# A change to a kernel

A Trainium2 kernel in raw Bass. Each change is traced through the code before it is run; then its result is given, and at the end why.

## The inputs

From the reference program:

~~~python
kernel_name = 'mk_metaformer_d1_conv_nhwc128_5be36a'
~~~

The reference program's inputs, by name, type and shape:

~~~text
x: float32 [1, 512, 512, 128]
L0_conv_Wa1: float32 [128, 16]
L0_conv_ba1: float32 [16]
L0_conv_Wa2: float32 [128, 16]
L0_conv_ba2: float32 [16]
L0_conv_Wb1: float32 [128, 16]
L0_conv_bb1: float32 [16]
L0_conv_Wb2: float32 [128, 16]
L0_conv_bb2: float32 [16]
L0_conv_ln2_g: float32 [16]
L0_conv_ln2_b: float32 [16]
L0_conv_Wg: float32 [128, 128]
L0_conv_bg: float32 [128]
L0_conv_Wz: float32 [16, 128]
L0_conv_bz: float32 [128]
L0_ffn_gate_w: float32 [64, 128]
L0_ffn_gate_b: float32 [64]
L0_ffn_weight1: float32 [64, 129, 512]
L0_ffn_weight2: float32 [64, 513, 128]
~~~

## The kernel

This version passes the check below. Parts that the changes do not touch are left out, as marked.

~~~python
import math
from contextlib import ExitStack
import concourse.bass as bass
from concourse import mybir
F32 = mybir.dt.float32
I32 = mybir.dt.int32
U32 = mybir.dt.uint32
ALU = mybir.AluOpType
ACT = mybir.ActivationFunctionType
AX = mybir.AxisListType
P = 128
CZ = 128
C = 16
E = 64
HID = 512
K = 8
EPS_C = 1e-6
EPS_T = 1e-5
RSQRT_MAGIC = 0x5F3759DF
ROOT_CZ = math.sqrt(CZ)
SEED = 0x5F1FFFF9
ROOT_GAIN = 0.76283453
ROOT_A = (-2.0 * 1.68908173, 1.68908173 ** 2 + 0.69757253 ** 2)
ROOT_B = (-2.0 * 0.35966216, 0.35966216 ** 2 + 0.97660152 ** 2)
ROOT_UNIT = 1.0 / (ROOT_CZ * ROOT_GAIN) ** 2
UNIT = 1.0 / ROOT_GAIN ** 2
GT = 8
HT = GT // 2
U1 = 16
U2 = 8
ZB = 4
SLAB = 256
NPRE = 19
NX1 = 8
NX = 4
CH1 = 13
CH2 = 12
CH3 = 12
def since(eng, sem, value):
    if not (isinstance(value, int) and value <= 0):
        eng.wait_ge(sem, value)
def build(nc, x, Wa1, ba1, Wa2, ba2, Wb1, bb1, Wb2, bb2, ln2_g, ln2_b, Wg, bg, Wz, bz,
          gate_w, gate_b, weight1, weight2, out):
    N = x.shape[1]
    LN = N.bit_length() - 1
    NBLK = N // P
    GB = N // GT
    NG = NBLK * GB
    LGB = GB.bit_length() - 1
    NSLAB = NBLK * (N // SLAB)
    SB = N // SLAB
    GS = SLAB // GT
    NZ = NSLAB * C
    NCH = NG
    NCHUNK = NG // U1
    KB = N // P
    NPAIR = NG // 2
    NW = 4 * C + CZ + E
    EG = 8
    EC = E // EG
    EH = EG // 4
# ... lines 62 to 64 left out
    aT_dram = nc.dram_tensor("aT_dram", (NBLK, C, P, KB, P), F32, kind="Internal").ap()
    gate_dram = nc.dram_tensor("gate_dram", (NG, P, GT, CZ), F32, kind="Internal").ap()
    w_z_dram = nc.dram_tensor("w_z_dram", (P, HT, CZ), F32, kind="Internal").ap()
    cand_dram = nc.dram_tensor("cand_dram", (P, NCH, K + 1), F32, kind="Internal").ap()
    place_dram = nc.dram_tensor("place_dram", (P, NCH, K), U32, kind="Internal").ap()
    place_cells = place_dram.rearrange("p n k -> (p n k)").unsqueeze(1)
    ctx = ExitStack()
    with ctx:
        def sb(name, shape, dt=F32):
            return ctx.enter_context(nc.sbuf_tensor(name, shape, dt))
        def sem(name):
            return ctx.enter_context(nc.semaphore(name))
# ... lines 77 to 82 left out
        ARENA = 15424
        arena = sb("arena", [P, ARENA])
        top = [0]
        def carve(*shape):
            n = math.prod(shape)
            v = arena[:, top[0]:top[0] + n]
            top[0] += n
            assert top[0] <= ARENA, top[0]
            names = [f"d{i}" for i in range(len(shape))]
            return v.rearrange(f"p ({' '.join(names)}) -> p {' '.join(names)}",
                               **{m: s for m, s in zip(names[1:], shape[1:])})
        x_in = carve(NX1, GT, CZ)
        xT1 = carve(2, HT * P)
        g_at = top[0]
# ... lines 97 to 101 left out
        tmp1 = carve(4, 2 * GT)
        norm1 = carve(2, 2, 2 * GT)
        top[0] = g_at
        w_raw = carve(NW)
# ... lines 106 to 185 left out
        before = carve(P)
# ... lines 187 to 191 left out
        psum = ctx.enter_context(nc.psum_tensor("psum", [P, 8, 512], F32))
# ... lines 193 to 199 left out
        pool_gate = sem("pool_gate")
        act_gate = sem("act_gate")
        dve_gate = sem("dve_gate")
        sp_gate = sem("sp_gate")
        x_loaded = [sem(f"x_loaded{i}") for i in range(NX1)]
        bn_done = sem("bn_done")
        chain1 = sem("chain1")
        norm_ready = sem("norm_ready")
        xn_low = sem("xn_low")
        xn_high = sem("xn_high")
        xn_own = sem("xn_own")
        xt_psum = sem("xt_psum")
        xt_ready = sem("xt_ready")
# ... lines 213 to 287 left out
        def valid(n, end=NG):
            return not isinstance(n, int) or 0 <= n < end
        def phase1(eng, body):
            body(0)
            body(1)
            with eng.Fori(2, NCHUNK) as r:
                body(r)
            body(NCHUNK)
            body(NCHUNK + 1)
        def phase2(eng, body):
            for rr in range(GS // U2):
                body(rr, 0, rr)
            for h in range(1, NSLAB):
                at = h * (GS // U2)
                with eng.Fori(at, at + GS // U2 - 1) as r:
                    body(r, h, None)
                body(at + GS // U2 - 1, h, GS // U2 - 1)
            body(NSLAB * GS // U2, NSLAB, 0)
        def group_at(n):
            return (n >> LGB) & (NBLK - 1), n & (GB - 1)
        def chunk_of(r, u, lag):
            return r if u >= lag else r - 1
        def z_cols(slab):
            return slice((slab % SB) * SLAB, (slab % SB + 1) * SLAB)
        def z_step(r, h, rr, u):
            if rr is not None:
                done = (r * U2 + u) // 2 + NPRE
                return (done, done // C, done % C) if done < NZ else None
            if h >= NSLAB - 1:
                return None
            return r * (U2 // 2) + u // 2 + NPRE, h + 1, (r - h * (GS // U2)) * (U2 // 2) + u // 2 + NPRE - C
        def zn_step(r, h, rr, u):
            if rr is None:
                return h, (r - h * (GS // U2)) * (U2 // ZB) + u // ZB + 2
            batch = (r * U2 + u) // ZB + 2
            return (batch // (GS // ZB), batch % (GS // ZB)) if batch < NG // ZB else None
        def turns(r, h, rr, u):
            return rr is None or (r * U2 + u) // ZB + 1 < NG // ZB
        def expert(ii, q):
            return (q & 1) * 32 + (q >> 1) * 16 + ii
        WEIGHT_DMAS = 5 + 4 + 1 + 2 + 1 + 1 + 3 * GT
        @block.sync
        def _(sp):
# ... lines 331 to 340 left out
            def body1(r):
                for u in range(U1):
                    n = r * U1 + u
                    if valid(n):
                        since(sp, xt_psum, 2 * (n - NX1) + 2)
                        sp.sem_inc(sp_gate, 1)
                        sp.dma_start(x_in[:, u % NX1], x_groups[group_at(n)]).then_inc(x_loaded[u % NX1], 16)
                    m, v = n - 10, (u - 10) % U1
                    if valid(m):
                        sp.wait_ge(g_ready, 2 * m + 2)
                        sp.sem_inc(sp_gate, 1)
                        sp.dma_start(gate_dram[m], g_out[:, v % 4]).then_inc(g_stored[v % 4], 16)
                    rm, w = chunk_of(r, u, 8), (u - 8) % U1
                    if w in (5, 7, 9, 11) and valid(rm - 1, NCHUNK):
                        q = (w - 5) // 2
                        sp.wait_ge(at_out_ready, 4 * (rm - 1) + q + 1)
                        sp.sem_inc(sp_gate, 1)
                        blk, kb = ((rm - 1) >> 2) & (NBLK - 1), (rm - 1) & (KB - 1)
                        sp.dma_start(aT_dram[blk, HT * q:HT * (q + 1), :, kb, :].rearrange("c k i -> k c i"),
                                     at_out).then_inc(aT_stored, 16)
# ... lines 361 to 366 left out
            def load_a(zi, slab, c):
                sp.dma_start(at_in[:, zi % 2], aT_dram[slab // SB, c]).then_inc(a_loaded[zi % 2], 16)
# ... lines 369 to 406 left out
            for s in range(2):
                sp.wait_ge(cand_stored[s], NG // 8 * 32)
            sp.wait_ge(ends, 4)
            sp.dma_start(cand_all, cand_dram).then_inc(cand_back, 16)
            for half in range(2):
                sp.dma_start(w1_last[half * E:(half + 1) * E], weight1[:, CZ, :]).then_inc(last_in, 16)
                sp.dma_start(w2_last[half * E:(half + 1) * E], weight2[:, HID, :]).then_inc(last_in, 16)
            sp.wait_ge(mine_ready, 1)
            sp.dma_start(pair[0:E, 1], mine[E:2 * E]).then_inc(pair_in, 16)
            sp.wait_ge(send_ready, 1)
            sp.dma_start(got[E:2 * E], send[0:E, 1]).then_inc(got_in, 16)
            for c in range(EC):
                sp.wait_ge(h1_done, c + 1)
                for q in range(4):
                    e = expert(c * EH, q)
                    sp.dma_start(w_sb[:, e:e + EH].rearrange("p e (g o) -> p e g o", g=4),
                                 weight2[e:e + EH, 0:HID, :].rearrange("e (p g) o -> p e g o", g=4)
                                 ).then_inc(w2_in[c], 16)
        @block.gpsimd
        def _(pool):
            G = nc.gpsimd
            G.memset(ident[:, :], 0.0).then_inc(filled, 1)
            G.memset(blockmean, 1.0 / C).then_inc(filled, 1)
            G.memset(ones_row, 1.0 / CZ).then_inc(filled, 1)
            G.memset(neg_mean, -1.0 / CZ).then_inc(filled, 1)
            pool.wait_ge(filled, 4)
            G.affine_select(out=ident[:, :], in_=ident[:, :], compare_op=ALU.not_equal, fill=1.0,
                            base=0, pattern=[[-1, P]], channel_multiplier=1).then_inc(filled, 1)
            bm = blockmean.rearrange("p (j c) -> p j c", c=C)
            G.affine_select(out=bm, in_=bm, compare_op=ALU.is_ge, fill=0.0, base=0,
                            pattern=[[-C, GT], [0, C]], channel_multiplier=1).then_inc(filled, 1)
            pool.wait_ge(filled, 6)
            G.affine_select(out=bm, in_=bm, compare_op=ALU.is_ge, fill=0.0, base=C - 1,
                            pattern=[[C, GT], [0, C]], channel_multiplier=-1).then_inc(filled, 1)
            def body1(r):
                for u in range(U1):
                    n = r * U1 + u
                    if not valid(n):
                        continue
                    s, par, i = u % NX1, u // 2 % 2, u % 2 * GT
                    pool.wait_ge(norm_ready, r * (U1 // 2) + u // 2 + 1)
                    pool.sem_inc(pool_gate, 1)
                    for t in range(GT - 1):
                        norm = G.tensor_scalar(x_in[:, s, t], x_in[:, s, t], norm1[:, par, 0, i + t:i + t + 1],
                                               norm1[:, par, 1, i + t:i + t + 1], ALU.mult, ALU.add)
                        if t == HT - 1:
                            norm.then_inc(xn_low, 1)
                    norm.then_inc(xn_high, 1)
            phase1(pool, body1)
            pool.drain()
            pool.sem_inc(first_over, 1)
            pool.wait_ge(first_over, 5)
            def add_step(zi, slab, c, slot):
                par = slab % 2
                static = isinstance(c, int)
                if static and c == 0:
                    return
                if static and c == 1:
                    since(pool, zfin_done, slab * CH3)
                pool.wait_ge(z_ready, zi + 1)
                if not (static and c == 1):
                    pool.wait_ge(z_summed, 2 * (zi - slab) - 2)
                    pool.sem_inc(pool_gate, 1)
                    G.tensor_tensor(z_sum, z_sum, z[:, par, c, :], ALU.add).then_inc(z_summed, 1)
                    pool.wait_ge(z_squared, zi - slab)
                    pool.sem_inc(pool_gate, 1)
                    G.tensor_tensor(z_var, z_var, z_sq[:, slot], ALU.add).then_inc(z_summed, 1)
                else:
                    G.tensor_copy(z_sum, z[:, par, c, :]).then_inc(z_summed, 1)
                    pool.wait_ge(z_squared, zi - slab)
                    G.tensor_copy(z_var, z_sq[:, slot]).then_inc(z_summed, 1)
                if static and c == C - 1:
                    G.memset(z[:, par, 0, :], 0.0).then_inc(z_cleared, 1)
            def make_zn(slab, part, done):
                par = slab % 2
                at = bass.ds(part * (ZB * GT), ZB * GT) if not isinstance(part, int) else slice(part * ZB * GT, (part + 1) * ZB * GT)
                if isinstance(part, int) and part == 0:
                    pool.wait_ge(zfin_done, CH3 * (slab + 1))
                    pool.wait_ge(z_cleared, slab + 1)
                since(pool, znt_psum, done)
                pool.sem_inc(pool_gate, 1)
                G.tensor_tensor(zn.rearrange("p s c -> p c s"), z[:, par, :, at],
                                z_mean[:, at].unsqueeze(1).to_broadcast([P, C, ZB * GT]), ALU.subtract).then_inc(zn_half, 1)
                pool.wait_ge(zn_half, done + 1)
                pool.sem_inc(pool_gate, 1)
                G.tensor_tensor(zn, zn, z_scale[:, at].unsqueeze(2).to_broadcast([P, ZB * GT, C]),
                                ALU.mult).then_inc(zn_ready, 1)
            for zi in range(C):
                add_step(zi, 0, zi, zi % 2)
            make_zn(0, 0, 0)
            for zi in range(C, NPRE):
                add_step(zi, 1, zi % C, zi % 2)
            make_zn(0, 1, 1)
            def body2(r, h, rr):
                for u in range(U2):
                    n = r * U2 + u
                    if valid(n):
                        s = u % NX
                        pool.wait_ge(xg_loaded[s], (r * (U2 // NX) + u // NX + 1) * 16)
                        pool.wait_ge(gated_low, n + 1)
                        pool.sem_inc(pool_gate, 1)
                        G.tensor_tensor(yg[:, s, 0:HT], yg[:, s, 0:HT], xg[:, s, 0:HT], ALU.add)
                        pool.wait_ge(gated, n + 1)
                        G.tensor_tensor(yg[:, s, HT:GT], yg[:, s, HT:GT], xg[:, s, HT:GT], ALU.add).then_inc(y_ready, 1)
                    for back in (3, 1) if u % ZB == 1 else ():
                        step = z_step(r, h, rr, u - back)
                        if step and valid(n - back):
                            add_step(*step, ((u - back) // 2 + NPRE) % 2)
                    batch = zn_step(r, h, rr, u) if u % ZB == 3 and valid(n) else None
                    if batch:
                        make_zn(*batch, r * (U2 // ZB) + u // ZB + 2)
            phase2(pool, body2)
            pool.drain()
            pool.sem_inc(ends, 1)
            pool.wait_ge(ends, 4)
            G.iota(iota16.bitcast(I32), pattern=[[1, 2 * K]], base=0, channel_multiplier=0).then_inc(tail_pool, 1)
            G.iota(base_col.bitcast(I32), pattern=[[0, 1]], base=0, channel_multiplier=NCH * K).then_inc(tail_pool, 1)
            G.memset(ones_m, 1.0).then_inc(tail_pool, 1)
            G.memset(before, 1.0).then_inc(tail_pool, 1)
            pool.wait_ge(tail_pool, 4)
            G.affine_select(out=before, in_=before, compare_op=ALU.is_gt, fill=0.0,
                            base=0, pattern=[[1, P]], channel_multiplier=-1).then_inc(tail_pool, 1)
            pool.wait_ge(cell_ready, 1)
            for k in range(K):
                pool.indirect_dma_start(out=place_got[:, k:k + 1], out_offset=None, in_=place_cells,
                                        in_offset=bass.IndirectOffsetOnAxis(ap=cell[:, k:k + 1], axis=0)
                                        ).then_inc(places_in, 16)
            pool.wait_ge(tok_ready, 1)
            for k in range(K // 2):
                pool.indirect_dma_start(out=rows[:, k], out_offset=None, in_=out_rows,
                                        in_offset=bass.IndirectOffsetOnAxis(ap=tok_u[:, k:k + 1], axis=0)
                                        ).then_inc(rows_in, 16)
            G.memset(pooled1, 0.0).then_inc(cleared, 1)
            G.memset(hidden4, 0.0).then_inc(cleared, 1)
            pool.wait_ge(final_ready, 1)
            for k in range(K // 2):
                pool.indirect_dma_start(out=out_rows,
                                        out_offset=bass.IndirectOffsetOnAxis(ap=tok_w[:, k:k + 1], axis=0),
                                        in_=rows[:, k], in_offset=None, bounds_check=N * N - 1, oob_is_err=False
                                        ).then_inc(rows_out, 16)
            pool.wait_ge(rows_out, 16 * K // 2)
        @block.scalar
        def _(act):
            A = nc.scalar
            for j in range(GT):
                act.dma_start(wz_raw[j * C:(j + 1) * C, :], Wz).then_inc(weights_in, 16)
                act.dma_start(ln2_col[j * C:(j + 1) * C, 0:1], ln2_g.unsqueeze(1)).then_inc(weights_in, 16)
                act.dma_start(ln2_col[j * C:(j + 1) * C, 1:2], ln2_b.unsqueeze(1)).then_inc(weights_in, 16)
            act.wait_ge(weights_ready, 1)
            act.dma_start(w_z_dram, w_z_made).then_inc(w_z_parked, 16)
            def body1(r):
                for u in range(U1):
                    n = r * U1 + u
                    for half in range(2):
                        m, v = n - 1, (u - 1) % U1
                        if valid(m):
                            banks = psum[:, 2 + 2 * half:4 + 2 * half, 0:2 * (4 * C + CZ)].rearrange(
                                "p b (t c) -> p b t c", t=2)
                            act.wait_ge(proj_ready, 2 * m + half + 1)
                            if isinstance(m, int) and m == 0 and half == 0:
                                act.wait_ge(w_z_parked, 16)
                            if half == 0:
                                since(act, g_stored[v % 4], (chunk_of(r, u, 1) * (U1 // 4) + v // 4) * 16)
                                act.sem_inc(act_gate, 1)
                            A.activation(g_out[:, v % 4, half * HT:(half + 1) * HT].rearrange("p (b t) c -> p b t c", b=2),
                                         banks[:, :, :, 4 * C:], ACT.Sigmoid).then_inc(g_ready, 1)
                            if half == 0:
                                since(act, prod_ready, m - 1)
                            A.activation(proj[:, v % 2, half * HT:(half + 1) * HT].rearrange("p (b t) c -> p b t c", b=2),
                                         banks[:, :, :, 0:4 * C], ACT.Copy).then_inc(p1_ready, 1)
                        if valid(n):
                            act.wait_ge(xt_psum, 2 * n + half + 1)
                            since(act, proj_ready, 2 * (n - 1) + half + 1)
                            A.activation(xT1[:, half], psum[:, half, :], ACT.Copy, bias=1.0).then_inc(xt_ready, 1)
                    m, v = n - 2, (u - 2) % U1
                    if valid(m):
                        act.wait_ge(prod_ready, m + 1)
                        rm = chunk_of(r, u, 2)
                        act.wait_ge(at_psum, 4 * rm + 4)
                        act.sem_inc(act_gate, 1)
                        blk, g = group_at(m)
                        A.activation(ba_all[:, bass.ds(blk, 2), :, bass.ds(g * GT, GT)],
                                     prod.rearrange("p (w c) t -> p w c t", w=2), ACT.Sigmoid).then_inc(ab_ready, 1)
            phase1(act, body1)
            act.wait_ge(ab_ready, NG)
            act.wait_ge(g_ready, 2 * NG)
            act.wait_ge(p1_ready, 2 * NG)
            act.sem_inc(first_over, 1)
            act.wait_ge(first_over, 5)
            def square(zi, slab, c, slot):
                static = isinstance(c, int)
                if static and c == 0:
                    return
                act.wait_ge(z_ready, zi + 1)
                since(act, z_summed, 30 * slab + (2 * (c - 2) if not static or c > 2 else 0))
                act.sem_inc(act_gate, 1)
                A.activation(z_sq[:, slot], z[:, slab % 2, c, :], ACT.Square).then_inc(z_squared, 1)
            def move_znt(bank, slot, done):
                act.wait_ge(znt_psum, done + 1)
                A.activation(znT[:, slot], psum[:, bank, :].rearrange("p (g i) -> p g i", i=P), ACT.Copy, bias=1.0).then_inc(znt_ready, 1)
            for zi in range(C):
                square(zi, 0, zi, zi % 2)
            for zi in range(C, NPRE):
                square(zi, 1, zi % C, zi % 2)
            move_znt(5, 0, 0)
            def body2(r, h, rr):
                for u in range(U2):
                    n = r * U2 + u
                    if h == NSLAB - 1:
                        if u == 0:
                            act.wait_ge(z_psum, NZ)
                        for i in range(E // GS):
                            e = (r - h * (GS // U2)) * (U2 * E // GS) + u * (E // GS) + i
                            act.dma_start(w_sb[:, e], weight1[e, 0:CZ, :]).then_inc(w1_in, 16)
                    k = n - 1
                    if valid(k):
                        act.wait_ge(y_psum, n)
                        since(act, l_psum, n - 1)
                        A.activation(yT, psum[:, 2:4, :], ACT.Copy).then_inc(yt_ready, 1)
                    m, v = n - 4, (u - 4) % U2
                    if valid(m):
                        b, s = v // 4, v % 4
                        act.wait_ge(max_done, m + 1)
                        A.activation(negmax[:, v % 2], cand[:, b, s, 0:1], ACT.Copy, scale=-1.0).then_inc(neg_max, 1)
                        act.wait_ge(neg_max, m + 1)
                        act.wait_ge(cand_done, m + 1)
                        act.sem_inc(act_gate, 1)
                        A.activation(psum[:, 6, :], psum[:, 6, :], ACT.Exp, bias=negmax[:, v % 2],
                                     accum_out=cand[:, b, s, K:K + 1]).then_inc(exp_done, 1)
                    if valid(m) and v % 4 == 3:
                        act.wait_ge(exp_done, m + 1)
                        act.sem_inc(act_gate, 1)
                        at = slice(m - 3, m + 1) if isinstance(m, int) else bass.ds(m - 3, 4)
                        act.dma_start(cand_dram[:, at, :], cand[:, b]).then_inc(cand_stored[b], 16)
                        act.dma_start(place_dram[:, at, :], place[:, b]).then_inc(cand_stored[b], 16)
                    step = z_step(r, h, rr, u - 1) if u % 2 == 1 else None
                    if step:
                        square(*step, (u // 2 + NPRE) % 2)
                    if u % ZB == 1 and valid(n) and turns(r, h, rr, u):
                        move_znt(7, (u // ZB + 1) % 2, r * (U2 // ZB) + u // ZB + 1)
            phase2(act, body2)
            for s in range(2):
                act.wait_ge(cand_stored[s], NG // 8 * 32)
            act.sem_inc(ends, 1)
            act.wait_ge(neg_ready, 1)
            A.activation(ex_all, cand_v.rearrange("p (n k) -> p n k", k=K)[:, :, 0], ACT.Exp, bias=mine[:, 2 * K:2 * K + 1]).then_inc(ex_ready, 1)
            act.wait_ge(neg_ready, 2)
            A.activation(small[0:E, 2:4], small[0:E, 0:2], ACT.Exp).then_inc(ex_ready, 1)
            A.activation(top_v[0:E], top_v[0:E], ACT.Exp, bias=small[0:E, 4:5]).then_inc(ex_ready, 1)
            act.wait_ge(hpre_ready, 1)
            A.activation(hid, hpre, ACT.Gelu).then_inc(hid_ready, 1)
        @block.vector
        def _(dve):
            V = nc.vector
            dve.wait_ge(weights_in, 16 * WEIGHT_DMAS)
            dve.wait_ge(filled, 7)
            V.tensor_scalar(wz_fold, wz_raw, ln2_col[:, 0:1], None, ALU.mult)
            V.tensor_scalar(wz_bias, wz_raw, ln2_col[:, 1:2], None, ALU.mult)
            V.tensor_scalar(bz_row[0:1, :], bz_row[0:1, :], CZ / C, None, ALU.mult)
            V.tensor_tensor(z_mask, blockmean[:, 0:HT * C:C], blockmean[:, HT * C:GT * C:C], ALU.add)
            V.drain()
            V.tensor_tensor(wz_bias, wz_bias, wz_fold, ALU.subtract)
            dve.wait_ge(setup_pe, 1)
            V.tensor_copy(w_raw[:, 4 * C + CZ:NW], psum[:, 0, 0:E])
            V.drain().then_inc(setup_dve, 1)
            dve.wait_ge(setup_pe, 3)
            V.tensor_tensor(w_all[:, :], w_raw[:, 0:4 * C + CZ], psum[:, 1, 0:4 * C + CZ], ALU.add)
            V.tensor_tensor(w_exp[:, :], w_raw[:, 4 * C + CZ:NW], psum[:, 1, 4 * C + CZ:NW], ALU.add)
            V.tensor_tensor(wz_fold, wz_fold, psum[:, 2, 0:CZ], ALU.add)
            V.drain()
            V.tensor_scalar(wz_fold, wz_fold, float(C), None, ALU.mult)
            V.drain()
            for j in range(HT):
                V.tensor_scalar(w_z_made[:, j, :], wz_fold, z_mask[:, j:j + 1], None, ALU.mult)
            V.drain().then_inc(weights_ready, 1)
            def root_op(i, v, y, t, q):
                if i == 0:
                    return V.tensor_scalar(t.bitcast(I32), v.bitcast(I32), 1, None, ALU.arith_shift_right)
                if i == 1:
                    return V.tensor_scalar(y.bitcast(I32), t.bitcast(I32), -1.0, float(SEED), ALU.mult, ALU.add)
                if i == 2:
                    return V.tensor_tensor(t, y, y, ALU.mult)
                if i == 3:
                    return V.tensor_tensor(t, t, v, ALU.mult)
                if i == 4:
                    return V.scalar_tensor_tensor(q, t, ROOT_A[0], t, ALU.add, ALU.mult)
                if i == 5:
                    return V.scalar_tensor_tensor(t, t, ROOT_B[0], t, ALU.add, ALU.mult)
                if i == 6:
                    return V.scalar_tensor_tensor(y, q, ROOT_A[1], y, ALU.add, ALU.mult)
                return V.scalar_tensor_tensor(y, t, ROOT_B[1], y, ALU.add, ALU.mult)
            def spread_op(i, st, tmp, eps, square=0):
                if i == 0:
                    return V.tensor_tensor(tmp[:, 0], st[:, :, 1], st[:, :, 4], ALU.subtract)
                if i == 1:
                    return V.scalar_tensor_tensor(tmp[:, 1], st[:, :, 2], CZ * eps, st[:, :, 5], ALU.add, ALU.add)
                if i == 2:
                    return V.scalar_tensor_tensor(tmp[:, square], tmp[:, 0], ROOT_UNIT * CZ / 4.0, tmp[:, 0], ALU.mult, ALU.mult)
                return V.scalar_tensor_tensor(tmp[:, 1], tmp[:, 1], ROOT_UNIT, tmp[:, square], ALU.mult, ALU.add)
            def norm_op(i, par, base):
                st, y, mean = st1[:, par], norm1[:, par, 0], norm1[:, par, 1]
                if i > 1:
                    dve.wait_ge(chain1, base + i)
                    dve.sem_inc(dve_gate, 1)
                if i < 3:
                    spread_op(i, st, tmp1, EPS_C, 2).then_inc(chain1, 1)
                elif i == 3:
                    V.scalar_tensor_tensor(mean, tmp1[:, 0], 0.5, st[:, :, 4], ALU.mult, ALU.add).then_inc(chain1, 1)
                elif i == 4:
                    spread_op(3, st, tmp1, EPS_C, 2).then_inc(chain1, 1)
                elif i < 13:
                    root_op(i - 5, tmp1[:, 1], y, tmp1[:, 3], tmp1[:, 2]).then_inc(chain1, 1)
                else:
                    V.scalar_tensor_tensor(mean, mean, -1.0, y, ALU.mult, ALU.mult).then_inc(norm_ready, 1)
            def body1(r):
                for u in range(U1):
                    n = r * U1 + u
                    even = u % 2 == 0
                    cu = u - 2 if even else u - 3
                    b = r * (U1 // 2) + cu // 2
                    chains = valid(b, NPAIR)
                    par = cu // 2 % 2
                    base = b * CH1
                    def chain(*ops):
                        if chains:
                            for i in ops:
                                norm_op(i, par, base)
                    def product(m, v):
                        if valid(m):
                            dve.wait_ge(p1_ready, 2 * m + 2)
                            since(dve, ab_ready, m)
                            dve.sem_inc(dve_gate, 1)
                            V.tensor_tensor(prod.rearrange("p w t -> p t w"), proj[:, v % 2, :, 2 * C:4 * C],
                                            proj[:, v % 2, :, 0:2 * C], ALU.mult).then_inc(prod_ready, 1)
                    def stats(t):
                        if valid(n):
                            last = V.bn_stats(st1[:, u // 2 % 2, u % 2 * GT + t], x_in[:, u % NX1, t])
                            if t == GT - 1:
                                last.then_inc(bn_done, 1)
                    if chains and even:
                        dve.wait_ge(bn_done, 2 * b + 2)
                        since(dve, xn_high, 2 * b - 2)
                        since(dve, xn_own, 2 * b - 2)
                        dve.sem_inc(dve_gate, 1)
                        chain(0, 1)
                    else:
                        chain(13)
                    if valid(n):
                        dve.wait_ge(x_loaded[u % NX1], (r * (U1 // NX1) + u // NX1 + 1) * 16)
                    stats(0)
                    if even:
                        chain(2, 3)
                    stats(1)
                    if even:
                        chain(4)
                    stats(2)
                    if even:
                        chain(5)
                    stats(3)
                    if even:
                        chain(6)
                    product(n - 7, u - 7)
                    if even:
                        chain(7)
                    stats(4)
                    if even:
                        chain(8)
                    stats(5)
                    if even:
                        chain(9)
                    stats(6)
                    if even:
                        chain(10)
                    stats(7)
                    if even:
                        chain(11)
                    m, v = n - 3, u - 3
                    if valid(m):
                        dve.wait_ge(norm_ready, (r * (U1 // 2) + v // 2) + 1)
                        V.tensor_scalar(x_in[:, v % NX1, GT - 1], x_in[:, v % NX1, GT - 1],
                                        norm1[:, v // 2 % 2, 0, v % 2 * GT + GT - 1:v % 2 * GT + GT],
                                        norm1[:, v // 2 % 2, 1, v % 2 * GT + GT - 1:v % 2 * GT + GT],
                                        ALU.mult, ALU.add).then_inc(xn_own, 1)
                    if even:
                        chain(12)
                    rm, w = chunk_of(r, u, 5), (u - 5) % U1
                    if w in (5, 7, 9, 11) and valid(rm - 1, NCHUNK):
                        q = (w - 5) // 2
                        dve.wait_ge(at_psum, 4 * (rm - 1) + q + 1 + 16)
                        since(dve, aT_stored, (4 * (rm - 1) + q) * 16)
                        dve.sem_inc(dve_gate, 1)
                        V.tensor_copy(at_out, psum[:, 6 + q % 2, :].rearrange("p (c i) -> p c i", i=P)
                                      ).then_inc(at_out_ready, 1)
            phase1(dve, body1)
            V.drain().then_inc(first_over, 1)
            dve.wait_ge(first_over, 5)
            def take_z(zi, slab, c, bank):
                dve.wait_ge(z_psum, zi + 1)
                if isinstance(c, int) and c == 0:
                    since(dve, zn_half, (slab - 1) * (GS // ZB))
                    V.tensor_copy(z[:, slab % 2, 0, :], psum[:, bank, 0:SLAB]).then_inc(z_ready, 1)
                else:
                    dve.wait_ge(z_ready, zi)
                    dve.sem_inc(dve_gate, 1)
                    V.tensor_tensor(z[:, slab % 2, c, :], psum[:, bank, 0:SLAB], z[:, slab % 2, 0, :], ALU.subtract
                                    ).then_inc(z_ready, 1)
            def zfin_op(i, slab):
                base = slab * CH3
                if i == 0:
                    dve.wait_ge(z_summed, 30 * (slab + 1))
                    since(dve, zn_ready, slab * (GS // ZB))
                    dve.sem_inc(dve_gate, 1)
                    V.tensor_scalar(z_mean, z_sum, 1.0 / C, None, ALU.mult).then_inc(zfin_done, 1)
                    return
                dve.wait_ge(zfin_done, base + i)
                dve.sem_inc(dve_gate, 1)
                if i == 1:
                    V.scalar_tensor_tensor(z_tmp, z_mean, -UNIT, z_mean, ALU.mult, ALU.mult).then_inc(zfin_done, 1)
                elif i == 2:
                    V.tensor_scalar(z_var, z_var, UNIT / C, UNIT * EPS_T, ALU.mult, ALU.add).then_inc(zfin_done, 1)
                elif i == 3:
                    V.tensor_tensor(z_var, z_var, z_tmp, ALU.add).then_inc(zfin_done, 1)
                else:
                    root_op(i - 4, z_var, z_scale, z_tmp, z_sq[:, 1]).then_inc(zfin_done, 1)
            for zi in range(C):
                take_z(zi, 0, zi, 7 - zi % 2)
            for i in range(CH3):
                zfin_op(i, 0)
            for zi in range(C, NPRE):
                take_z(zi, 1, zi % C, 7 - zi % 2)
            def root2_op(i, par, base):
                st = st2[:, par]
                if i > 1:
                    dve.wait_ge(chain2, base + i)
                    dve.sem_inc(dve_gate, 1)
                if i < 4:
                    spread_op(i, st, tmp2, EPS_T).then_inc(chain2, 1)
                else:
                    root_op(i - 4, tmp2[:, 1], yroot[:, par], tmp2[:, 2], tmp2[:, 3]).then_inc(chain2, 1)
            def body2(r, h, rr):
                for u in range(U2):
                    n = r * U2 + u
                    even = u % 2 == 0
                    p = r * (U2 // 2) + (u - 2) // 2
                    chains = even and valid(p, NPAIR)
                    cpar, cbase = (u - 2) // 2 % 2, p * CH2
                    fin = n // GS + 1 if rr == 3 and n // GS + 1 < NSLAB else None
                    def chain(*ops):
                        if chains:
                            for i in ops:
                                root2_op(i, cpar, cbase)
                    def chain_last():
                        done = r * (U2 // 2) + (u - 3) // 2
                        if not even and valid(done, NPAIR):
                            root2_op(CH2 - 1, (u - 3) // 2 % 2, done * CH2)
                    def finish(*ops):
                        if fin:
                            for i in ops:
                                zfin_op(i, fin)
                    if valid(n):
                        s = u % NX
                        dve.wait_ge(h_psum, n + 1)
                        dve.wait_ge(g_loaded[s], (r * (U2 // NX) + u // NX + 1) * 16)
                        dve.sem_inc(dve_gate, 1)
                        tiles = yg[:, s, 0:HT].rearrange("p t c -> p (t c)")
                        V.tensor_tensor(tiles, psum[:, 0, :], tiles, ALU.mult).then_inc(gated_low, 1)
                    if chains:
                        dve.wait_ge(ybn_done, 2 * p + 2)
                        dve.sem_inc(dve_gate, 1)
                        chain(0, 1)
                    chain_last()
                    if valid(n):
                        tiles = yg[:, s, HT:GT].rearrange("p t c -> p (t c)")
                        V.tensor_tensor(tiles, psum[:, 1, :], tiles, ALU.mult).then_inc(gated, 1)
                    m, v = n - 4, (u - 4) % U2
                    b, s = v // 4, v % 4
                    if valid(m):
                        dve.wait_ge(lt_psum, m + 1)
                        if s == 0:
                            since(dve, cand_stored[b], chunk_of(r, u, 4) * 32)
                        dve.sem_inc(dve_gate, 1)
                        V.max(out=cand[:, b, s, 0:K], in_=psum[:, 6, :]).then_inc(max_done, 1)
                    if valid(m):
                        dve.wait_ge(max_done, m + 1)
                        dve.sem_inc(dve_gate, 1)
                        V.max_index(out=place[:, b, s], in_max=cand[:, b, s, 0:K], in_values=psum[:, 6, :]).then_inc(cand_done, 1)
                    k, w = n - 3, (u - 3) % U2
                    if valid(k):
                        dve.wait_ge(l_psum, k + 1)
                        since(dve, lt_psum, k)
                        dve.sem_inc(dve_gate, 1)
                        dve.wait_ge(chain2, (r * (U2 // 2) + (u - 3) // 2 + 1) * CH2)
                        dve.sem_inc(dve_gate, 1)
                        root = yroot[:, w // 2 % 2, w % 2 * GT:(w % 2 + 1) * GT]
                        V.tensor_tensor(logit, psum[:, 4 + w % 2, :].rearrange("p (t e) -> p t e", e=E),
                                        root.unsqueeze(2).to_broadcast([P, GT, E]), ALU.mult).then_inc(logit_ready, 1)
                    bn = valid(n)
                    def stats(t):
                        if bn:
                            last = V.bn_stats(st2[:, u // 2 % 2, u % 2 * GT + t], yg[:, u % NX, t])
                            if t == GT - 1:
                                last.then_inc(ybn_done, 1)
                    if bn:
                        dve.wait_ge(y_ready, n + 1)
                    if u == 2:
                        finish(0)
                    if u == 3:
                        finish(6)
                    stats(0)
                    chain(2)
                    if u == 2:
                        finish(1)
                    stats(1)
                    chain(3)
                    if u == 3:
                        finish(7)
                    stats(2)
                    chain(4)
                    if u == 2:
                        finish(2)
                    if u == 3:
                        finish(8)
                    stats(3)
                    chain(5)
                    if u == 3:
                        finish(9)
                    stats(4)
                    chain(6)
                    if u == 2:
                        finish(3)
                    if u == 3:
                        finish(10)
                    stats(5)
# ... lines 940 to 955 left out
            def rsqrt(v, y, t):
                V.tensor_scalar(t.bitcast(I32), v.bitcast(I32), 1, None, ALU.arith_shift_right)
                V.drain()
                V.tensor_scalar(y.bitcast(I32), t.bitcast(I32), -1.0, float(RSQRT_MAGIC), ALU.mult, ALU.add)
                for _ in range(3):
                    V.drain()
                    V.tensor_tensor(t, y, y, ALU.mult)
                    V.drain()
                    V.scalar_tensor_tensor(t, t, -0.5, v, ALU.mult, ALU.mult)
                    V.drain()
                    V.scalar_tensor_tensor(y, t, 1.5, y, ALU.add, ALU.mult)
                V.drain()
            def scales(st, tmp, root, eps, twice_mean):
                even, odd = st[:, :, 1], st[:, :, 4]
                V.drain()
                V.tensor_tensor(tmp[:, 0], even, odd, ALU.subtract)
                V.scalar_tensor_tensor(tmp[:, 2], st[:, :, 2], CZ * eps, st[:, :, 5], ALU.add, ALU.add)
                V.tensor_tensor(twice_mean, even, odd, ALU.add)
                V.drain()
                V.scalar_tensor_tensor(tmp[:, 3], tmp[:, 0], CZ / 4.0, tmp[:, 0], ALU.mult, ALU.mult)
                V.drain()
                V.tensor_tensor(tmp[:, 1], tmp[:, 2], tmp[:, 3], ALU.add)
                V.drain()
                rsqrt(tmp[:, 1], root, tmp[:, 2])
# ... lines 980 to 1129 left out
        def _(pe):
            PE = nc.tensor
# ... lines 1132 to 1142 left out
            def body1(r):
                for u in range(U1):
                    n = r * U1 + u
                    loads, m = valid(n), n - 1
                    projects = valid(m)
                    for half in range(2):
                        if loads:
                            pe.wait_ge(xn_low if half == 0 else xn_high, n + 1)
                            if half == 1:
                                pe.wait_ge(xn_own, n + 1)
                        if loads or projects:
                            since(pe, xt_ready, 2 * m + half + 1)
                        if projects:
                            since(pe, p1_ready, 2 * (m - 1) + half + 1)
                        for t in range(HT):
                            if loads:
                                xt = PE.transpose(psum[:, half, t * P:(t + 1) * P], x_in[:, u % NX1, half * HT + t], ident[:, :])
                            if projects:
                                at = t % 2 * (4 * C + CZ)
                                pr = PE.matmul(psum[:, 2 + 2 * half + t // 2, at:at + 4 * C + CZ],
                                               xT1[:, half, t * P:(t + 1) * P], w_all[:, :], start=True, stop=True)
                        if loads:
                            xt.then_inc(xt_psum, 1)
                        if projects:
                            pr.then_inc(proj_ready, 1)
                    if 4 <= u < 12 and valid(r - 1, NCHUNK):
                        blk, kb = ((r - 1) >> 2) & (NBLK - 1), (r - 1) & (KB - 1)
                        q = (u - 4) // 2
                        if u == 4:
                            pe.wait_ge(ab_ready, r * U1)
                        if u % 2 == 0:
                            since(pe, at_out_ready, 4 * (r - 1) + q - 1)
                        for i in range(2):
                            c = 2 * (u - 4) + i
                            last = PE.transpose(psum[:, 6 + q % 2, c % 4 * P:(c % 4 + 1) * P],
                                                ba_all[:, blk + 1, c, kb * P:(kb + 1) * P], ident[:, :])
                        if u % 2 == 1:
                            last.then_inc(at_psum, 1)
# ... lines 1181 to 1185 left out
            def make_z(zi, slab, c, slot, bank):
                for k in range(KB):
                    last = PE.matmul(psum[:, bank, 0:SLAB], at_in[:, slot, k], ba_all[:, k, c, z_cols(slab)],
                                     start=(k == 0), stop=(k == KB - 1))
                last.then_inc(z_psum, 1)
            def turn_zn(bank):
                for g in range(ZB):
                    last = PE.transpose(psum[:, bank, g * P:(g + 1) * P],
                                        zn[:, g * GT:(g + 1) * GT, :].rearrange("p s c -> p (s c)"), ident[:, :])
                last.then_inc(znt_psum, 1)
            def make_h(u):
                for half in range(2):
                    rows = slice(half * HT * C, (half + 1) * HT * C)
                    last = PE.matmul(psum[:, half, :], znT[rows, u // ZB % 2, u % ZB],
                                     w_z[rows].rearrange("p t c -> p (t c)"), start=True, stop=True)
                last.then_inc(h_psum, 1)
# ... lines 1202 to 1309 left out
_INS = ["x", "L0_conv_Wa1", "L0_conv_ba1", "L0_conv_Wa2", "L0_conv_ba2", "L0_conv_Wb1", "L0_conv_bb1",
        "L0_conv_Wb2", "L0_conv_bb2", "L0_conv_ln2_g", "L0_conv_ln2_b", "L0_conv_Wg", "L0_conv_bg",
        "L0_conv_Wz", "L0_conv_bz", "L0_ffn_gate_w", "L0_ffn_gate_b", "L0_ffn_weight1", "L0_ffn_weight2"]
def kernel(**inputs):
# ... lines 1314 to 1320 left out
    for name in _INS:
        a = _np.ascontiguousarray(inputs[name])
        arrays[f"in_{name}_dram"] = a
        args.append(nc.dram_tensor(f"in_{name}_dram", a.shape, _mybir.dt.from_np(a.dtype), kind="ExternalInput").ap())
    shape = inputs["x"].shape
    args.append(nc.dram_tensor("out_0_dram", shape, _mybir.dt.from_np(_np.dtype("float32")), kind="ExternalOutput").ap())
# ... lines 1327 to 1330 left out
~~~

## The check

Each version is built for the chip and then run in the instruction-level simulator with its race detector on. The run must end, and the outputs must be finite and agree with the reference within bounds. A version can fail by a data race, a semaphore race, a deadlock, NaN or inf, wrong values, a read of memory that it has not written, or a refusal by the build. The simulator fills memory that was never written with NaN and refuses most reads of bytes that still belong to an earlier tile.

## Change 1, to the kernel above

~~~diff
--- before.py
+++ after.py
@@ -554,9 +554,17 @@
                 act.dma_start(ln2_col[j * C:(j + 1) * C, 1:2], ln2_b.unsqueeze(1)).then_inc(weights_in, 16)
             act.wait_ge(weights_ready, 1)
             act.dma_start(w_z_dram, w_z_made).then_inc(w_z_parked, 16)
+            def normalise(v, pairs):
+                act.wait_ge(norm_ready, pairs)
+                act.sem_inc(act_gate, 1)
+                at = v % 2 * GT + GT - 1
+                A.activation(x_in[:, v % NX1, GT - 1], x_in[:, v % NX1, GT - 1], ACT.Identity,
+                             scale=norm1[:, v // 2 % 2, 0, at:at + 1], bias=norm1[:, v // 2 % 2, 1, at:at + 1]).then_inc(xn_own, 1)
             def body1(r):
                 for u in range(U1):
                     n = r * U1 + u
+                    if valid(n):
+                        normalise(u, r * (U1 // 2) + u // 2 + 1)
                     for half in range(2):
                         m, v = n - 1, (u - 1) % U1
                         if valid(m):
@@ -578,10 +586,10 @@
                             act.wait_ge(xt_psum, 2 * n + half + 1)
                             since(act, proj_ready, 2 * (n - 1) + half + 1)
                             A.activation(xT1[:, half], psum[:, half, :], ACT.Copy, bias=1.0).then_inc(xt_ready, 1)
-                    m, v = n - 2, (u - 2) % U1
+                    m, v = n - 3, (u - 3) % U1
                     if valid(m):
                         act.wait_ge(prod_ready, m + 1)
-                        rm = chunk_of(r, u, 2)
+                        rm = chunk_of(r, u, 3)
                         act.wait_ge(at_psum, 4 * rm + 4)
                         act.sem_inc(act_gate, 1)
                         blk, g = group_at(m)
@@ -780,13 +788,6 @@
                     stats(7)
                     if even:
                         chain(11)
-                    m, v = n - 3, u - 3
-                    if valid(m):
-                        dve.wait_ge(norm_ready, (r * (U1 // 2) + v // 2) + 1)
-                        V.tensor_scalar(x_in[:, v % NX1, GT - 1], x_in[:, v % NX1, GT - 1],
-                                        norm1[:, v // 2 % 2, 0, v % 2 * GT + GT - 1:v % 2 * GT + GT],
-                                        norm1[:, v // 2 % 2, 1, v % 2 * GT + GT - 1:v % 2 * GT + GT],
-                                        ALU.mult, ALU.add).then_inc(xn_own, 1)
                     if even:
                         chain(12)
                     rm, w = chunk_of(r, u, 5), (u - 5) % U1
~~~

### Trace

1. The diff, hunk by hunk.
 - Hunk 1: ScalarE gains `normalise(v, pairs)`. It waits on `norm_ready`, increments `act_gate`, rewrites `x_in[:, v % NX1, GT - 1]` in place with Identity, reads `norm1`, and increments `xn_own`. It is called at the head of each `body1` step n.
 - Hunk 2: the `ba_all` Sigmoid lag goes from `n - 2` to `n - 3`, and `chunk_of(r, u, 2)` becomes `chunk_of(r, u, 3)`. This touches `prod`, `ba_all`, `prod_ready`, `at_psum` and `ab_ready`.
 - Hunk 3: VectorE loses its normalisation of token GT-1, with its `norm_ready` wait and its `xn_own` increment.

2. Operands and values. `norm1` is carved as (2, 2, 16). For tile u = 5: slot 5, pair parity 5 // 2 % 2 = 0, and at = 1*8 + 7 = 15. The removed block had, for v = 5, `v % 2 * GT + GT - 1` = 15 and the same parity. Pool uses `i = u % 2 * GT` with t up to 6, so columns 8..14; the two engines split columns and tokens without overlap. Row 0 is the reciprocal root, and row 1 after op 13 is `mean * -1 * y`. So scale*x + bias is what mult, add gave. The Trainium skill's ScalarE page gives `func(scale * in + bias)` with `[128,1]` pointer operands for both, and names identity as filler in every table set. The operands are fp32 SBUF columns on 128 partitions, which is legal.

3. Who writes the bytes before the new read? The chain for pair b waits `bn_done >= 2b+2` before op 0, and `last.then_inc(bn_done, 1)` sits on the bn_stats of exactly t = 7, which itself followed `x_loaded`. Op 13 waits `chain1` at base+13 and carries `norm_ready`. ScalarE waits for b+1 with `r * (U1 // 2) + u // 2 + 1`: tiles 0 and 1 give 1; tile 37 (r = 2, u = 5) gives 16+2+1 = 19, and pair 18 is the 19th. The load, the statistics and both norm rows therefore precede the read.

4. Can `norm1` be overwritten while ScalarE still reads it? Pair b shares parity with pair b-2, tiles 2b-4 and 2b-3. The kept line `since(dve, xn_own, 2 * b - 2)` demands tiles 0..2b-3 complete. For b = 5: `xn_own >= 8`, tiles 0..7, and pair 3 is tiles 6 and 7. `xn_own` still has one incrementing engine, now ScalarE, in tile order. The question closes on that line.

5. Does `x_in` stay guarded? PE half 1 waits `pe.wait_ge(xn_own, n + 1)` before transposing token 7, and the reload waits `xt_psum` at `2 * (n - NX1) + 2`. Tile 8 reuses slot 0 after both halves of tile 0 are transposed. This holds.

6. The removed VectorE wait on `norm_ready` also held later VectorE work behind op 13. What leaned on it? Pair b+1 op 0 writes `tmp1[:, 0]`, whose last reader, op 3, was awaited by op 4. Op 1 writes `tmp1[:, 1]`, last read by op 8 and awaited by op 9. The next writer of the same `norm1` half is pair b+2, behind `xn_high` and `xn_own`, whose producers waited for op 13. `st1` is last read by op 3. Nothing was left resting on the removed wait.

7. Could the new early wait deadlock ScalarE? At step n = 2b it needs op 13, issued at the start of VectorE step n+3.
 - First trip: n = 0 needs VectorE steps 0..2, i.e. loads 0..2, with no products and `since` skipped on negative values. It proceeds.
 - Middle: n = 40 needs VectorE through step 42. Product 35 wants `p1_ready` 72 (ScalarE step 36) and `ab_ready` 35, tiles 0..34, the last at step 37. Chain pair 20 wants `xn_own` 38, tile 37. Load 42 wants tile 34 transposed. All are behind step 40.

8. Does `prod_ready` close a cycle with the longer lag? In step n the proj write waits `prod_ready >= m - 1 = n - 2`, so product n-3, issued in VectorE step n+4. That product needs `since(dve, ab_ready, m)` = n-3, tiles 0..n-4. With lag 3, tile n-4 is sigmoided at the end of ScalarE step n-1. For n = 40: product 37, `ab_ready` 37, tile 36, step 39. It fits with nothing to spare. VectorE step 44 also starts pair 21: `xn_own` 40, tile 39, done in step 39. The end-of-step Sigmoid waits for the same product 37, so it adds no new demand. `prod` is a single buffer, and that `ab_ready` wait protects it.

9. PE and the output copies. At u = 4 of chunk r PE waits `ab_ready, r * U1`; tile 16r-1 is now sigmoided at ScalarE step 16r+2, two steps before PE step 16r+4. That Sigmoid needs product 16r-1 in VectorE step 16r+6. VectorE's first copy of the chunk comes at u = 10 and needs PE's u = 5, so no copy of this chunk stands before it; the copy at u = 0 needs the previous chunk's u = 11. PE at u = 8 waits for the u = 10 copy; VectorE step 16r+10 needs `xn_own` 16r+6 (tile 16r+5) and `ab_ready` 16r+3 (tile 16r+2, ScalarE step 16r+5). Both precede ScalarE step 16r+9, the first that waits for PE step 16r+9. No ring closes.

10. The `ba_all` reuse guard. `at_psum` starts phase 1 at 16, as VectorE's `+ 1 + 16` shows. Tile m of chunk rm waits `4 * rm + 4`, which is 16 + 4*(rm-3): chunks up to rm-4 transposed, the ones whose second half is overwritten. For u = 0..2, m lies in chunk r-1, and `chunk_of(r, u, 3)` gives r-1. This matches.

11. Last trips. With NG a multiple of 16, tile NG-1 is normalised at step NG-1, needing op 13 at VectorE step NG+2; `body(NCHUNK)` runs it because pair (NG-2)/2 is valid. Its Sigmoid falls at step NG+2, after product NG-1 in VectorE step NG+6, where no chain is live. ScalarE then waits `ab_ready, NG` behind its last normalisation, since its queue is strict FIFO, before `first_over`. PE's `first_over` lines are left out, but the printed ScalarE wait covers its own accesses.

12. Weighing: no unordered access, cycle or miscounted wait was found. The riskiest new access is the ScalarE read of `norm1` beside VectorE's rewrite, closed by `since(dve, xn_own, 2 * b - 2)`. The tightest ordering, `prod_ready` against `ab_ready`, fits exactly at lag 3. The forecast is a pass.

Verdict before the run: it passes the check (chance of passing: 90 in 100).

### Result

The version passed the check. It also gave the right result on a Trainium2 chip.

## Why change 1 passed

A near version deadlocked:

~~~text
DeadlockException: Deadlock detected!
simulate(): machine quiescent with 5 timeline(s) still parked — deadlock:
  The program has branches, so an instruction said to be still to come may never run.
  Core 0: ACT is stuck at I-9213 (EventSemaphore, just before kernel.py:561): norm_ready (Sem121) is 128 and must be >= 129. Everything found on this core that adds to it has run; DVE I-14186 (TensorScalarPtr, kernel.py:729) is the last in program order.
[cut]
~~~

From that version to this one:

~~~diff
--- before.py
+++ after.py
@@ -555,5 +555,5 @@
             act.wait_ge(weights_ready, 1)
             act.dma_start(w_z_dram, w_z_made).then_inc(w_z_parked, 16)
-            def normalise(m, v, pairs):
+            def normalise(v, pairs):
                 act.wait_ge(norm_ready, pairs)
                 act.sem_inc(act_gate, 1)
@@ -564,4 +564,6 @@
                 for u in range(U1):
                     n = r * U1 + u
+                    if valid(n):
+                        normalise(u, r * (U1 // 2) + u // 2 + 1)
                     for half in range(2):
                         m, v = n - 1, (u - 1) % U1
@@ -585,6 +587,4 @@
                             since(act, proj_ready, 2 * (n - 1) + half + 1)
                             A.activation(xT1[:, half], psum[:, half, :], ACT.Copy, bias=1.0).then_inc(xt_ready, 1)
-                    if valid(n + 1):
-                        normalise(n + 1, u + 1, r * (U1 // 2) + (u + 1) // 2 + 1)
                     m, v = n - 3, (u - 3) % U1
                     if valid(m):
@@ -596,5 +596,4 @@
                         A.activation(ba_all[:, bass.ds(blk, 2), :, bass.ds(g * GT, GT)],
                                      prod.rearrange("p (w c) t -> p w c t", w=2), ACT.Sigmoid).then_inc(ab_ready, 1)
-            normalise(0, 0, 1)
             phase1(act, body1)
             act.wait_ge(ab_ready, NG)
~~~

The easiest place to break was the last trip of `with eng.Fori(2, NCHUNK) as r`. There `valid` starts with `not isinstance(n, int)`, so a loop-register tile index is always accepted, even past the end.

The message's 128 fits one `norm_ready` increment per pair: 128 pairs, so NG = 256 and NCHUNK = 16. The near version called `normalise(n + 1, u + 1, ...)` under `if valid(n + 1)`. At r = 15, u = 15 that is tile 256, which does not exist, and the wait is 15·8 + 16//2 + 1 = 129. ScalarE parked there, exactly as reported ("is 128 and must be >= 129"). The other parked timelines likely follow from it.

The passing version calls `normalise(u, r * (U1 // 2) + u // 2 + 1)` for tile n itself. Inside the loop n ends at 255 and the wait at 120 + 7 + 1 = 128. In `body(NCHUNK)` and `body(NCHUNK + 1)` n is an integer of 256 or more, so `valid` really rejects it.

The rule comes from the code. The other risk, reuse of `norm1`, is kept by `since(dve, xn_own, 2 * b - 2)`; the cycle through `prod` is broken because tile n-4's Sigmoid ends in step n-1.

The trace in hindsight. Steps 3, 7 and 8 carry the pass: the wait is b+1, and product n-3 needs only tile n-4's Sigmoid.

Step 11 is false in "needing op 13 at VectorE step NG+2". Op 13 of pair b runs at step 2b+3; for b = 127 that is 257, or NG+1. The verdict is unaffected.

Step 11 also ran the end without asking what `valid` does with a register index in the final `Fori` trip, the point where the near version failed; step 3's formula gives 128 there.

Step 11 leaned partly on left-out PE lines and said so; step 10 inferred the starting 16 from `+ 1 + 16`. The result shows no deadlock from the earlier ScalarE wait, and the chip gave the right result.

To carry over. When a step moved to another engine looks one index ahead inside a register loop, check the last loop trip by hand: a guard that accepts every non-integer index does not drop the tile past the end, and its wait can exceed all increments.
